# A change to a kernel

A Trainium2 kernel in raw Bass. Each change is traced through the code before it is run; then its result is given, and at the end why.

## The inputs

The reference program's inputs, by name, type and shape:

~~~text
x: float32 [8, 128, 128]
ctx_1024: float32 [8, 77, 128]
mask_1x1xSxS2_bk1: bool [1, 1, 128, 77]
L0_attn_ln_gamma: float32 [128]
L0_attn_ln_beta: float32 [128]
L0_attn_w_qkv: float32 [128, 384]
L0_attn_b_qkv: float32 [384]
L0_attn_w_out: float32 [128, 128]
L0_attn_b_out: float32 [128]
L0_xattn_Wq: float32 [128, 128]
L0_xattn_Wkv: float32 [128, 256]
L0_xattn_Wp: float32 [128, 128]
L0_xattn_bp: float32 [128]
L0_xattn_ln_g: float32 [8]
L0_xattn_ln_b: float32 [8]
L0_ffn_gate_w: float32 [8, 128]
L0_ffn_down_w: float32 [8, 64, 128]
L0_ffn_down_b: float32 [8, 64]
L0_ffn_up_w: float32 [8, 128, 64]
L0_ffn_up_b: float32 [8, 128]
L1_attn_ln_w: float32 [128]
L1_attn_ln_b: float32 [128]
L1_attn_r_w1: float32 [128, 64]
L1_attn_r_b1: float32 [64]
L1_attn_r_w2: float32 [64, 1]
L1_attn_r_b2: float32 [1]
L1_attn_Wq: float32 [128, 128]
L1_attn_bq: float32 [128]
L1_attn_Wk: float32 [128, 128]
L1_attn_bk: float32 [128]
L1_attn_Wv: float32 [128, 128]
L1_attn_bv: float32 [128]
L1_attn_Wo: float32 [128, 128]
L1_attn_bo: float32 [128]
L1_attn_in_w: float32 [128, 512]
L1_attn_conv_w: float32 [256, 4]
L1_attn_conv_b: float32 [256]
L1_attn_xproj_w: float32 [256, 40]
L1_attn_dt_w: float32 [8, 256]
L1_attn_dt_b: float32 [256]
L1_attn_A_log: float32 [256, 16]
L1_attn_Dp: float32 [256]
L1_attn_out_w: float32 [256, 128]
L1_xattn_W_q: float32 [128, 128]
L1_xattn_W_k: float32 [128, 128]
L1_xattn_W_v: float32 [128, 128]
L1_xattn_W_o: float32 [128, 128]
L1_ffn_gate_w: float32 [128, 8]
L1_ffn_Wg: float32 [8, 128, 256]
L1_ffn_Wu: float32 [8, 128, 256]
L1_ffn_Wd: float32 [8, 256, 128]
~~~

## The kernel

This version passes the check below. Parts that the changes do not touch are left out, as marked.

~~~python
from contextlib import ExitStack
import math
import numpy as np
import concourse.bass as bass
from concourse import mybir
F32 = mybir.dt.float32
BF16 = mybir.dt.bfloat16
U8 = mybir.dt.uint8
ALU = mybir.AluOpType
ACT = mybir.ActivationFunctionType
AX = mybir.AxisListType
B, T, D = 8, 128, 128
H, HD = 16, 8
G = 4
J = H // G
NU = B * G
NC = 77
VW = 32
HB = B // 2
E0, BN = 8, 64
KSEL = T // 4
TS = T - KSEL
DC, DS, DTR = 4, 16, 8
DIN = 2 * D
NH = DIN // 128
E1, IW = 8, 256
NI = IW // 128
EPS = 1e-5
MASKED = -1e30
K_PARTS = [(0, 32), (32, 64), (64, 96)] + [(n, n + 8) for n in range(96, B * H, 8)]
class Ring:
    def __init__(self, banks, full, copied, jobs):
        self.banks, self.full, self.copied, self.jobs = banks, full, copied, jobs
        self.index = {name: n for n, name in enumerate(jobs)}
        self.filled = self.emptied = 0
    def fill(self, pe, name):
        n, size = self.filled, len(self.banks)
        assert self.jobs[n] == name, (self.jobs[n], name)
        if n >= size:
            pe.wait_ge(self.copied, n - size + 1)
        self.filled += 1
        return self.banks[n % size]
    def take(self, reader, name):
        n = self.emptied
        assert self.jobs[n] == name, (self.jobs[n], name)
        reader.wait_ge(self.full, n + 1)
        self.emptied += 1
        return self.banks[n % len(self.banks)]
    def wait_copied(self, eng, *names):
        eng.wait_ge(self.copied, max(self.index[n] for n in names) + 1)
    def drain(self, pe):
        if self.filled:
            pe.wait_ge(self.copied, self.filled)
class Count:
    def __init__(self, sem):
        self.sem, self.n = sem, 0
    def then(self, ins):
        ins.then_inc(self.sem, 1)
        self.n += 1
        return self.n
class Attention:
    def __init__(self, sem, name, nk, scale, kM, V, Wo, XB, Xout, masked=False):
        self.nk, self.scale, self.kM, self.V = nk, scale, kM, V
        self.Wo, self.XB, self.Xout, self.masked = Wo, XB, Xout, masked
# ... lines 65 to 86 left out
ACT_JOBS = (["ctxT.0", "ctxT.1", "x0T.0", "x0T.1", "q1.0", "k1.0", "q1.1", "k1.1"]
# ... lines 88 to 93 left out
DVE_JOBS = (["kv.0", "kv.1", "kv.2", "kv.3", "v1.0", "v1.1", "q2.0", "q2.1"]
            + ["x2T.1", "logits8", "cT", "cexp", "up.0", "up.1", "scol"]
            + ["cumU", "va", "BC.0", "BC.1", "dposA.0", "dposA.1", "dposS.0", "dposS.1", "dl.0", "dl.1", "x5T.1", "logits6"])
def build(nc, a, out):
    ctx = ExitStack()
    with ctx:
        _build(nc, ctx, a, out)
def _build(nc, ctx, a, out):
    def sb(name, shape, dt=F32):
        return ctx.enter_context(nc.sbuf_tensor(name, shape, dt))
    def sem(name):
        return ctx.enter_context(nc.semaphore(name))
    PS = ctx.enter_context(nc.psum_tensor("PS", [128, 8, 512], F32))
    ident = sb("ident", [128, 128])
    identb = sb("identb", [128, 128], BF16)
    before = sb("before", [128, 128])
    after = sb("after", [128, 128])
# ... lines 111 to 114 left out
    part_pick = sb("part_pick", [96, 32], BF16)
    spread8 = sb("spread8", [E0, E0 * BN])
    xprojBC = sb("xprojBC", [128, NH, 3 * 2 * DS])
    earlier = sb("earlier", [8, 8, 8])
# ... lines 119 to 141 left out
    rw1 = sb("rw1", [128, D // 2]); rb1 = sb("rb1", [D // 2, 1]); rw2 = sb("rw2", [D // 2, 1]); rb2 = sb("rb2", [128, 1])
    Wqkvo4 = sb("Wqkvo4", [128, 4, D]); bqk4 = sb("bqk4", [128, 2]); bv4 = sb("bv4", [128, D])
    posbias = sb("posbias", [128, D])
    inw4 = sb("inw4", [128, 2 * DIN]); convw = sb("convw", [128, DIN, DC]); convb = sb("convb", [128, NH])
    convin = sb("convin", [128, DC, DIN])
    xprojT = sb("xprojT", [DTR, NH, 128])
    Wdt = sb("Wdt", [128, NH, DIN])
    xproj = sb("xproj", [128, NH, DTR + 2 * DS]); dtw = sb("dtw", [DTR, DIN]); dtb = sb("dtb", [128, NH])
    Alog = sb("Alog", [128, NH, DS]); Aneg = sb("Aneg", [128, NH, DS]); Dp = sb("Dp", [128, NH])
    outw4 = sb("outw4", [128, NH, D]); diagD = sb("diagD", [128, NH, 128])
    gate6 = sb("gate6", [128, E1])
    X = [sb(f"X{i}", [128, B, D]) for i in range(2)]
    XH = sb("XH", [128, B, D])
    XB = sb("XB", [128, B, D])
    xT = sb("xT", [128, B, T])
    ctxT = sb("ctxT", [128, B, NC])
    qT = sb("qT", [128, B, T])
    qG = sb("qG", [128, 2, G, T])
    big = sb("big", [128, J * B * T + B * H * VW])
# ... lines 161 to 171 left out
    R = sb("R", [128, B, D]); st = sb("st", [128, B, 6]); mv = sb("mv", [128, B, 2]); ve = sb("ve", [128, B]); rstd = sb("rstd", [128, B])
# ... lines 173 to 177 left out
    aring = Ring([0, 1, 2, 3], sem("act_bank_full"), sem("act_bank_copied"), ACT_JOBS)
# ... lines 179 to 182 left out
    def event(name):
        if name not in ev:
            ev[name] = sem(name)
        return ev[name]
# ... lines 187 to 189 left out
    def bank4(i, p=128):
        return PS[0:p, i, :].rearrange("p (b t) -> p b t", b=4)
    x_src = a["x"].rearrange("b t d -> t b d")
    def col(ap):
        return ap.rearrange("(p o) -> p o", o=1)
    def row(ap, p=128):
        return ap.rearrange("(o n) -> o n", o=1).to_broadcast([p, ap.shape[0]])
# ... lines 197 to 233 left out
    def loaded(eng, *keys):
        for k in keys:
            eng.wait_ge(ld[k], need[k])
    def load(eng, *keys):
        for k in keys:
            for dst, src in loads[k]:
                eng.dma_start(dst, src, allow_slow_non_contiguous=True).then_inc(ld[k], 16)
    W768 = B * TS
    du = untransposed[:].rearrange("p (h n) -> p h n", h=NH)
    xc = V2full[:, 0:NH * W768].rearrange("p (h n) -> p h n", h=NH)
    zs = V2full[:, NH * W768:2 * NH * W768].rearrange("p (h n) -> p h n", h=NH)
    delta = big[:, 0:2 * W768].rearrange("p (h n) -> p h n", h=NH)
    def spare(t):
        return t[:].rearrange("p b d -> p (b d)")[:, 0:W768]
    dA = [big[:, (2 + i) * W768:(3 + i) * W768] for i in range(2)] + [spare(X[0])]
    dBu = [big[:, (4 + i) * W768:(5 + i) * W768] for i in range(2)] + [spare(xT)]
    hst = [big[:, (6 + i) * W768:(7 + i) * W768] for i in range(2)] + [spare(sq)]
    hC = [big[:, (8 + i) * W768:(9 + i) * W768] for i in range(2)] + [spare(XB), spare(ctxN)]
    NDA, NDB, NHS, NHC = len(dA), len(dBu), len(hst), len(hC)
    kM2flat = kM2[:].rearrange("p j b n -> p (j b n)")
    Bsb = [kM2flat[:, i * W768:(i + 1) * W768] for i in range(2)]
    Csb = [kM2flat[:, 2 * W768:3 * W768], spare(XH)]
    sp_abs = big[:, 2 * W768:4 * W768].rearrange("p (h n) -> p h n", h=NH)
    sp_exp = big[:, 4 * W768:6 * W768].rearrange("p (h n) -> p h n", h=NH)
    sp_log = big[:, 6 * W768:8 * W768].rearrange("p (h n) -> p h n", h=NH)
    sp_relu = big[:, 8 * W768:10 * W768].rearrange("p (h n) -> p h n", h=NH)
    PADT = DC - 1 + T
    xpT = sb("xpT", [128, B, PADT])
    hrT = big[0:D // 2, 2 * B * T:3 * B * T].rearrange("p (b t) -> p b t", b=B)
    Srow = big[:, 0:B * T].rearrange("p (b t) -> p b t", b=B)
# ... lines 264 to 276 left out
    BC, BC3 = Ebflat[:, 0:W768], Ebflat[:, W768:].bitcast(BF16)[:, 0:W768]
# ... lines 278 to 305 left out
    def _(pool):
        P_ = nc.gpsimd
        def step(ins):
            pool.wait_ge(pool_step.sem, pool_step.then(ins))
        def affine(t, op, pattern, multiplier=1):
            return P_.affine_select(out=t, in_=t, compare_op=op, fill=1.0, base=0, pattern=pattern,
                                    channel_multiplier=multiplier)
# ... lines 313 to 316 left out
        step(P_.memset(eps_col[:], EPS))
        affine(ident[:], ALU.not_equal, [[-1, 128]]).then_inc(const_ready, 1)
        pool.wait_ge(const_ready, 1)
        P_.memset(identb[:], 0.0)
        P_.memset(before[:], 0.0)
# ... lines 322 to 329 left out
        def value_ones(*values):
            for v in values:
                ins = P_.memset(v[:, :, :, HD:VW], 0.0)
            step(ins)
            for v in values:
                ins = P_.memset(v[:, :, :, HD:HD + 1], 1.0)
            ins.then_inc(event("v_ones"), 1)
        powers = Count(ln_rstd)
        def rstds():
            for c in range(2):
                pool.wait_ge(ln_var, powers.n + 1)
                h = slice(c * HB, (c + 1) * HB)
                powers.then(P_.tensor_tensor(out=rstd[:, h], in0=ve[:, h], in1=neg_half[:], op=ALU.pow))
        def attention_pool(at, query_jobs, meanwhile={}, later=None):
            def queries(b):
                aring.wait_copied(pool, query_jobs[b // HB])
                if b >= 2:
                    pool.wait_ge(at.scores_ready, G * (b - 1))
                P_.tensor_tensor(out=qG[:, b % 2], in0=qT[:, b, :].rearrange("p (o t) -> p o t", o=1).to_broadcast([128, G, T]),
                                 in1=groupmask[:].rearrange("p (g o) -> p g o", o=1).to_broadcast([128, G, T]), op=ALU.mult)\
                    .then_inc(at.queries_ready, 1)
# ... lines 351 to 355 left out
            for b in range(B):
                pool.wait_ge(at.eps_ready, b + 1)
                P_.tensor_tensor(out=rstd[:, b:b + 1], in0=ve[:, b:b + 1], in1=neg_half[:, 0:1], op=ALU.pow)\
                    .then_inc(at.rstd_ready, 1)
# ... lines 360 to 363 left out
        def wide(bias):
            return bias[:].rearrange("p (o n) -> p o n", o=1).to_broadcast([128, B, D])
# ... lines 366 to 370 left out
        P_.tensor_tensor(out=spread8[:].rearrange("p (e c) -> p e c", e=E0), in0=spread8[:].rearrange("p (e c) -> p e c", e=E0),
                         in1=ident[0:E0, 0:E0].rearrange("p (e o) -> p e o", o=1).to_broadcast([E0, E0, BN]), op=ALU.mult)
# ... lines 373 to 376 left out
        def key_squares():
            dring.wait_copied(pool, "kv.3")
            P_.tensor_tensor(out=sq[0:NC], in0=qc[0:NC], in1=qc[0:NC], op=ALU.mult).then_inc(event("k_sq"), 1)
        k_parts = iter(K_PARTS)
        def key_rstds():
            if (part := next(k_parts, None)) is None:
                return
            n = slice(*part)
            pool.wait_ge(event("k_ss"), 2)
            P_.tensor_tensor(out=hr1[0:NC, n], in0=hvar[0:NC, n], in1=half_bh[0:NC, 0:n.stop - n.start], op=ALU.pow)\
                .then_inc(event("k_rstd"), 1)
        def residual1():
            loaded(pool, "x0", "x1", "a1")
            step(P_.tensor_tensor(out=XB[:], in0=X[0][:], in1=X[0][:], op=ALU.add))
            P_.tensor_tensor(out=XB[:], in0=XB[:], in1=wide(bo1), op=ALU.add).then_inc(at1.xb_ready, 1)
        def residual2():
            loaded(pool, "l2")
            P_.tensor_tensor(out=XB[:], in0=X[1][:], in1=wide(bp2), op=ALU.add).then_inc(at2.xb_ready, 1)
        pool.wait_ge(event("groupmask"), 1)
        attention_pool(at1, ("q1.0", "q1.1"), {1: key_squares, 2: residual1, 3: key_rstds, 4: key_rstds, 5: key_rstds},
                       key_rstds)
        dring.wait_copied(pool, "q2.0")
        pool.wait_ge(aring.full, aring.index["k2.1"] + 1)
        P_.tensor_tensor(out=sq[:, 0:HB], in0=qc[:, 0:HB], in1=qc[:, 0:HB], op=ALU.mult).then_inc(event("q_sq"), 1)
        pool.wait_ge(at1.x_ready, B)
        attention_pool(at2, ("q2T.0", "q2T.1"), {1: residual2})
        loaded(pool, "ssm")
        for j in range(DC):
            P_.tensor_tensor(out=convin[:, j, :], in0=inw4[:, 0:DIN], in1=convw[:, :, j], op=ALU.mult)
        for k in range(3):
            P_.tensor_copy(xprojBC[:, :, 2 * DS * k:2 * DS * (k + 1)], xproj[:, :, DTR:])
        for h in range(NH):
            ins = P_.tensor_scalar(out=diagD[:, h, :], in0=ident[:], scalar1=Dp[:, h:h + 1], scalar2=None,
                                   op0=ALU.mult)
        ins.then_inc(event("ssm_weights"), 1)
        for c in range(2):
            h = slice(c * HB, (c + 1) * HB)
            pool.wait_ge(event("ve4_ready"), c + 1)
            P_.tensor_tensor(out=rstd4[:, h], in0=ve4[:, h], in1=neg_half[:], op=ALU.pow).then_inc(event("rstd4_ready"), 1)
        for c in range(2):
            h = slice(c * HB, (c + 1) * HB)
            P_.tensor_tensor(out=rstd[:, h], in0=ve[:, h], in1=neg_half[:], op=ALU.pow).then_inc(event("rstd3_ready"), 1)
        pool.wait_ge(event("equal_scores"), 1)
        P_.tensor_tensor(out=eq, in0=eq, in1=before[:].rearrange("p (o t) -> p o t", o=1).to_broadcast([128, B, T]),
                         op=ALU.mult).then_inc(event("equal_earlier"), 1)
        value_ones(V5[:])
        aring.wait_copied(pool, "qa")
        P_.tensor_tensor(out=qGa, in0=qTa.rearrange("p (o b) k -> p o b k", o=1).to_broadcast([128, G, B, KSEL]),
                         in1=groupmask[:].rearrange("p (g o q) -> p g o q", o=1, q=1).to_broadcast([128, G, B, KSEL]),
                         op=ALU.mult).then_inc(event("qa_copies"), 1)
        for n in range(NH * DS - 1):
            s = n // NH
            pool.wait_ge(event("c_copied"), s + 1)
            pool.wait_ge(event("h_ready"), n + 1)
            if n >= NHC:
                pool.wait_ge(event("hC_used"), n - NHC + 1)
            P_.tensor_tensor(out=hC[n % NHC], in0=hst[n % NHS], in1=Csb[s % 2], op=ALU.mult)\
                .then_inc(event("hC_ready"), 1)
        rstds()
        attention_pool(at5, ("q5.0", "q5.1"))
        rstds()
    @block.scalar
    def _(act):
        A_ = nc.scalar.activation
        def step(ins):
            act.wait_ge(act_step.sem, act_step.then(ins))
        def copy_out(name, dst, view, func=ACT.Identity, **kw):
            A_(dst, view(aring.take(act, name)), func, **kw).then_inc(aring.copied, 1)
        def masked(name, dst, view, scale, shift):
            i = aring.take(act, name)
            for j in range(J):
                ins = A_(dst(j), view(i), ACT.Identity, scale=scale[:, j:j + 1],
                         **({"bias": shift[:, j:j + 1]} if shift is not None else {}))
            ins.then_inc(aring.copied, 1)
        def bank_full(i):
            return PS[:, i, :]
        def bank_ctx(i):
            return PS[:, i, 0:HB * NC].rearrange("p (b n) -> p b n", b=HB)
        def half(t, c):
            return t[:, c * HB:(c + 1) * HB, :]
        def attention_scalar(at, between):
            nk = at.nk
            for s in range(-1, NU + 16):
                if 1 <= s <= NU:
                    u = s - 1
                    act.wait_ge(at.probsT_ready, u + 1)
                    if u >= 3:
                        act.wait_ge(at.pv_done, u - 2)
                    A_(PT[0:nk, u % 3, :, :], bank4(3 + u % 2, nk), ACT.Copy).then_inc(at.probsT_copied, 1)
                if s + 1 < NU:
                    u = s + 1
                    act.wait_ge(at.shifted, u + 1)
                    A_(Eb[:, u % 3, :, 0:nk], Eb[:, u % 3, :, 0:nk], ACT.Exp, scale=at.scale).then_inc(at.exp_ready, 1)
                if s >= 6 and (s - 6) % G == 0 and (s - 6) // G < B:
                    b = (s - 6) // G
                    act.wait_ge(at.pv_done, G * b + G)
                    if b:
                        act.wait_ge(at.out_ready, b)
                    A_(outT[:], bank4(5 + b % 2), ACT.Copy).then_inc(at.outT_copied, 1)
                if s >= 12 and (s - 12) % G == 0 and (s - 12) // G < B:
                    b = (s - 12) // G
                    act.wait_ge(at.normedT_ready, b + 1)
                    if b >= 2:
                        act.wait_ge(at.proj_ready, b - 1)
                    A_(oNT[:, b % 2, :], PS[:, 7, 0:128], ACT.Copy).then_inc(at.normedT_copied, 1)
                if s in between:
                    between[s]()
        tables = iter(range(8))
        def table(func):
            k = next(tables)
            A_(table_out[:, k:k + 1], eps_col[:], func)
# ... lines 488 to 499 left out
        def x1_half():
            copy_out("x1T.0", half(xT, 0), bank4)
            copy_out("down3T", down3T[:], bank_full)
        def mixture_weights():
            copy_out("up3T", up3T[:], bank4)
            copy_out("gate3T", gate3T[:], lambda i: PS[:, i, 0:E0])
# ... lines 506 to 508 left out
        def key2_copies(c):
            masked(f"k2.{c}", lambda j: kM2[:, j, c * HB:(c + 1) * HB, :], bank_ctx, sc2, sh2)
        key2_copies(0)
        table(ACT.Sqrt)
        act.wait_ge(event("q_ss"), 1)
        A_(hr0[:], hss[:], ACT.Sqrt, scale=1.0 / HD, bias=eps_col[:]).then_inc(event("q_std"), 1)
        table(ACT.Exp)
        key2_copies(1)
# ... lines 517 to 519 left out
        dring.wait_copied(act, "logits8")
        A_(g8[:], g8[:], ACT.Exp).then_inc(event("gate3_exp"), 1)
        for c in range(2):
            for t in range(4):
# ... lines 524 to 547 left out
        W384 = HB * TS
        def conv_silu(h, c):
            copy_out(f"conv.{h}.{c}", xc[:, h, c * W384:(c + 1) * W384], lambda i: PS[:, i, 0:W384], ACT.Silu,
                     bias=convb[:, h:h + 1])
        conv_silu(0, 0)
        act.wait_ge(event("pa_shifted"), 1)
        A_(Pa, Pa, ACT.Exp, scale=1 / math.sqrt(HD)).then_inc(event("pa_exp"), 1)
        loaded(act, "ssm")
        A_(Aneg[:], Alog[:], ACT.Exp).then_inc(event("a_exp"), 1)
        conv_silu(0, 1)
        for c in range(2):
            conv_silu(1, c)
        for h in range(NH):
            for c in range(2):
                i = aring.take(act, f"delta.{h}.{c}")
                w = slice(c * W384, (c + 1) * W384)
                A_(sp_abs[:, h, w], PS[:, i, 0:W384], ACT.Abs, bias=dtb[:, h:h + 1])
                A_(sp_relu[:, h, w], PS[:, i, 0:W384], ACT.Relu, bias=dtb[:, h:h + 1]).then_inc(aring.copied, 1)
            act.wait_ge(aring.copied, aring.emptied)
            A_(sp_exp[:, h, :], sp_abs[:, h, :], ACT.Exp, scale=-1.0).then_inc(event("sp_exp"), 1)
        for h in range(NH):
            act.wait_ge(event("sp_exp"), h + 1)
            A_(sp_log[:, h, :], sp_exp[:, h, :], ACT.Ln, bias=1.0).then_inc(event("sp_log"), 1)
        table(ACT.Exp)
        for h in range(NH):
            for c in range(2):
                copy_out(f"z.{h}.{c}", zs[:, h, c * W384:(c + 1) * W384], lambda i: PS[:, i, 0:W384], ACT.Copy)
        def decay(n):
            s, h = n // NH, n % NH
            if n < NH:
                act.wait_ge(event("delta_ready"), n + 1)
            if n >= NDA:
                act.wait_ge(event("h_ready"), n - NDA + 1)
            A_(dA[n % NDA].rearrange("p (b t) -> p b t", b=B)[:, :, 1:TS],
               delta[:, h, :].rearrange("p (b t) -> p b t", b=B)[:, :, 1:TS],
               ACT.Exp, scale=Aneg[:, h, s:s + 1]).then_inc(event("dA_ready"), 1)
        def copy_spread(s, ready, copied, bank, dst):
            act.wait_ge(event(ready), s + 1)
            A_(dst[s % 2].rearrange("p (c n) -> p c n", c=2), PS[:, bank:bank + 2, 0:W384], ACT.Copy)\
                .then_inc(event(copied), 1)
        for s in range(DS):
            if s >= 2:
                act.wait_ge(event("dBu_ready"), NH * (s - 1))
            copy_spread(s, "b_ready", "b_copied", 4, Bsb)
            if s == 0:
                for h in range(NH):
                    decay(h)
            if s >= 2:
                act.wait_ge(event("hC_ready"), NH * (s - 1))
            copy_spread(s, "c_ready", "c_copied", 6, Csb)
            if s:
                for h in range(NH):
                    decay(NH * s + h)
        A_(zs[:], zs[:], ACT.Silu).then_inc(event("z_ready"), 1)
        for c in range(2):
            copy_out(f"x4T.{c}", half(xT, c), bank4)
        for c in range(2):
            copy_out(f"q5.{c}", half(qT, c), bank4)
        attention_scalar(at5, {NU + 5: lambda: copy_out("x5T.0", half(xT, 0), bank4)})
        for k in range(E1 * NI * 2):
            if k == NI * 2:
                dring.wait_copied(act, "logits6")
                A_(aff[:], aff[:], ACT.Exp).then_inc(event("aff_exp"), 1)
            act.wait_ge(event("gate_ready"), k + 1)
            if k >= 4:
                act.wait_ge(event("hidden_ready"), k - 3)
            A_(silu6[k % 4], PS[:, k % 2, :], ACT.Silu).then_inc(event("silu_ready"), 1)
    @block.vector
    def _(dve):
        V_ = nc.vector
        def step(ins):
            dve.wait_ge(dve_step.sem, dve_step.then(ins))
        def take(name):
            return dring.take(dve, name)
        def bank_full(i, p=128, n=512):
            return PS[0:p, i, 0:n]
        def half(t, c):
            return t[:, c * HB:(c + 1) * HB, :]
        var_sent = Count(ln_var)
        def norm_stats(src, c):
            for b in range(c * HB, (c + 1) * HB):
                ins = V_.bn_stats(st[:, b, :], src[:, b, :])
            step(ins)
            for b in range(c * HB, (c + 1) * HB):
                ins = V_.bn_aggr(mv[:, b, :], st[:, b, :])
            step(ins)
            var_sent.then(V_.tensor_scalar(ve[:, c * HB:(c + 1) * HB], mv[:, c * HB:(c + 1) * HB, 1], EPS, None, ALU.add))
        def norm_apply(src, dst, done, c):
            norm_apply.taken += 1
            dve.wait_ge(ln_rstd, norm_apply.taken)
            for b in range(c * HB, (c + 1) * HB):
                ins = V_.tensor_scalar(dst[:, b, :], src[:, b, :], mv[:, b, 0:1], rstd[:, b:b + 1],
                                       ALU.subtract, ALU.mult)
            ins.then_inc(event(done), 1)
        norm_apply.taken = 0
        def centre(W, k):
            w = W.rearrange("p (h d) -> p h d", h=H)
            step(V_.tensor_reduce(wmean[:, k, :], w, axis=AX.X, op=ALU.add))
            step(V_.tensor_scalar(wmean[:, k, :], wmean[:, k, :], 1.0 / HD, None, ALU.mult))
            return V_.tensor_tensor(w, w, wmean[:, k, :].rearrange("p (h o) -> p h o", o=1).to_broadcast([128, H, HD]),
                                    ALU.subtract)
        def head_sums(rows, squares, sums):
            dve.wait_ge(event(squares), 1)
            V_.tensor_reduce(hss[0:rows], sq[0:rows].rearrange("p b (h d) -> p (b h) d", d=HD), axis=AX.X,
                             op=ALU.add).then_inc(event(sums), 1)
            dve.wait_ge(event(sums), 1)
            V_.tensor_scalar(hvar[0:rows], hss[0:rows], 1.0 / HD, EPS, ALU.mult, ALU.add).then_inc(event(sums), 1)
            dve.wait_ge(event(sums), 2)
        def head_scale(rows, rstds, done):
            V_.tensor_tensor(sq[0:rows].rearrange("p b (h d) -> p (b h) d", d=HD),
                             qc[0:rows].rearrange("p b (h d) -> p (b h) d", d=HD),
                             rstds[0:rows].rearrange("p (n o) -> p n o", o=1).to_broadcast([rows, B * H, HD]),
                             ALU.mult).then_inc(event(done), 1)
        def attention_vector(at, between):
            nk = at.nk
            def scores(u):
                return PS[:, u % 3, 0:J * nk].rearrange("p (j k) -> p j k", j=J)
# ... lines 665 to 671 left out
                def row_of(lag):
                    b = (s - lag) // G
                    return b if s >= lag and (s - lag) % G == 0 and b < B else None
# ... lines 675 to 721 left out
        def wide(v, shape):
            return v.rearrange("p (b o) -> p b o", o=1).to_broadcast(shape)
# ... lines 724 to 748 left out
        def weights2():
            loaded(dve, "l2")
            centre(Wq2[:], 1).then_inc(event("w2_centred"), 1)
            step(V_.tensor_reduce(dmask[:], ident[:].rearrange("p (h d) -> p d h", d=HD), axis=AX.X, op=ALU.add))
            step(V_.tensor_tensor(gbpick[:], gbrow2[:], dmask[:].rearrange("p (o d) -> p o d", o=1).to_broadcast([128, 2, HD]),
                                  ALU.mult))
            step(V_.tensor_reduce(gb2[:], gbpick[:], axis=AX.X, op=ALU.add))
            V_.tensor_scalar(sc2[:], headmask[:], gb2[:, 0:1], None, ALU.mult)
            V_.tensor_scalar(sh2[:], headmask[:], gb2[:, 1:2], None, ALU.mult).then_inc(event("small2"), 1)
        def weights5():
            loaded(dve, "l5")
            V_.tensor_scalar(maskneg[:], mask8[:], MASKED, None, ALU.mult)
            step(V_.tensor_reduce(nmasked[:], mask8[:], axis=AX.X, op=ALU.add))
            step(V_.tensor_scalar(anykey[:], nmasked[:], float(NC), None, ALU.is_lt))
        def key_variances():
            head_sums(NC, "k_sq", "k_ss")
# ... lines 765 to 876 left out
        W384 = HB * TS
        for c in range(2):
            V_.tensor_copy(BC[:, c * W384:(c + 1) * W384], PS[0:96, take(f"BC.{c}"), 0:W384]).then_inc(dring.copied, 1)
        dve.wait_ge(dring.copied, dring.emptied)
        step(V_.tensor_copy(BCh, BC))
# ... lines 882 to 884 left out
        V_.tensor_copy(BC3[32:64], BCm[32:64])
        V_.tensor_tensor(BC3[64:96], BC[64:96], BCm[64:96], ALU.subtract).then_inc(event("bc_parts"), 1)
        dve.wait_ge(event("a_exp"), 1)
        V_.tensor_scalar(Aneg[:], Aneg[:], -1.0, None, ALU.mult)
# ... lines 889 to 906 left out
        for h in range(NH):
            dve.wait_ge(event("delta_ready"), h + 1)
            V_.tensor_tensor(du[:, h, :], delta[:, h, :], xc[:, h, :], ALU.mult).then_inc(event("du_ready"), 1)
        def scan(m):
            dve.wait_ge(event("dBu_ready"), m + 1)
            dve.wait_ge(event("dA_ready"), m + 1)
            if m >= NHS:
                dve.wait_ge(event("hC_ready"), m - NHS + 1)
            V_.tensor_tensor_scan(hst[m % NHS], dA[m % NDA], dBu[m % NDB], 0.0, ALU.mult, ALU.add)\
                .then_inc(event("h_ready"), 1)
        for n in range(NH * DS):
            s, h = n // NH, n % NH
            dve.wait_ge(event("b_copied"), s + 1)
            if n < NH:
                dve.wait_ge(event("du_ready"), n + 1)
            if n >= NDB:
                dve.wait_ge(event("h_ready"), n - NDB + 1)
            V_.tensor_tensor(dBu[n % NDB], du[:, h, :], Bsb[s % 2], ALU.mult).then_inc(event("dBu_ready"), 1)
            if n >= 1:
                scan(n - 1)
        scan(NH * DS - 1)
        n = NH * DS - 1
        dve.wait_ge(event("c_copied"), DS)
        dve.wait_ge(event("h_ready"), n + 1)
        dve.wait_ge(event("hC_used"), n - NHC + 1)
        V_.tensor_tensor(hC[n % NHC], hst[n % NHS], Csb[(DS - 1) % 2], ALU.mult).then_inc(event("last_hC_ready"), 1)
        V_.tensor_reduce(oaT.rearrange("p n (c q) -> p (n c) q", c=4), oa_heads.rearrange("p (b j) q -> p b q j", j=J),
                         axis=AX.X, op=ALU.add).then_inc(event("oaT_ready"), 1)
        dve.wait_ge(event("z_ready"), 1)
        for h in range(NH):
            dve.wait_ge(event("hC_used"), NH * (DS - 1) + h + 1)
            V_.tensor_tensor(xc[:, h, :].rearrange("p (c n) -> p c n", c=2), PS[:, 2 * h:2 * h + 2, 0:W384],
                             zs[:, h, :].rearrange("p (c n) -> p c n", c=2), ALU.mult).then_inc(event("y_gated"), 1)
        loaded(dve, "bc4")
        for c in range(2):
            V_.tensor_tensor(dpos[TS:T, c * HB:(c + 1) * HB, :],
                             PS[TS:T, take(f"dposA.{c}"), :].rearrange("p (b n) -> p b n", b=HB),
                             posbias[TS:T, :].rearrange("p (o n) -> p o n", o=1).to_broadcast([KSEL, HB, D]),
                             ALU.add).then_inc(dring.copied, 1)
        for c in range(2):
            V_.tensor_copy(dpos[0:TS, c * HB:(c + 1) * HB, :],
                           PS[0:TS, take(f"dposS.{c}"), :].rearrange("p (b n) -> p b n", b=HB)).then_inc(dring.copied, 1)
# ... lines 949 to 956 left out
        attention_vector(at5, {})
        V_.tensor_copy(half(xT, 1), bank4(take("x5T.1"))).then_inc(dring.copied, 1)
        dve.wait_ge(at5.x_ready, B)
        for e in range(E1 + 1):
# ... lines 961 to 997 left out
    def _(pe):
        M_ = nc.tensor.matmul
        def fill(ring, name):
            return ring.fill(pe, name)
        def half(t, c):
            return t[:, c * HB:(c + 1) * HB, :]
        def flat(ap):
            return ap.rearrange("p b t -> p (b t)")
        def transposes(name, srcs, rows, cols, ring=aring):
            i = fill(ring, name)
            for k, src in enumerate(srcs):
                ins = nc.tensor.transpose(PS[0:cols, i, k * rows:(k + 1) * rows], src, ident[0:rows, 0:rows])
            ins.then_inc(ring.full, 1)
        def product(ring, name, lhsT, rhs, rows=128, cols=512):
            i = fill(ring, name)
            M_(PS[0:rows, i, 0:cols], lhsT, rhs, start=True, stop=True).then_inc(ring.full, 1)
        def row_products(ring, name, lhsTs, rhs, rows=128, width=D):
            i = fill(ring, name)
            for k, lhsT in enumerate(lhsTs):
                ins = M_(PS[0:rows, i, k * width:(k + 1) * width], lhsT, rhs, start=True, stop=True)
            ins.then_inc(ring.full, 1)
        def transposed_half(stage, c, X_, ready, per_half, ring=aring):
            pe.wait_ge(ready, per_half * (c + 1))
            transposes(f"{stage}.{c}", [X_[:, b, :] for b in range(c * HB, (c + 1) * HB)], 128, 128, ring)
        def x_transposed(stage, X_, ready, per_half):
            for c in range(2):
                transposed_half(stage, c, X_, ready, per_half)
        def attention_tensor(at, between):
# ... lines 1026 to 1028 left out
            for s in range(-2, NU + 16):
# ... lines 1030 to 1042 left out
                def row_of(lag):
                    b = (s - lag) // G
                    return b if s >= lag and (s - lag) % G == 0 and b < B else None
# ... lines 1046 to 1050 left out
                if (b := row_of(11)) is not None:
                    pe.wait_ge(at.normed, b + 1)
                    if b:
                        pe.wait_ge(at.residual_ready, b)
                    nc.tensor.transpose(PS[:, 7, 0:128], oN[:, b % 2, :], ident[:]).then_inc(at.normedT_ready, 1)
                if (b := row_of(13)) is not None:
                    pe.wait_ge(at.normedT_copied, b + 1)
# ... lines 1058 to 1098 left out
        def x1_half():
            transposed_half("x1T", 0, X[1], at1.x_ready, HB)
            loaded(pe, "l3")
            transposes("down3T", [down3[:, k, :] for k in range(4)], 128, 128)
        def mixture_weights():
            transposes("up3T", [up3[:, 2 * k:2 * k + 2, :].rearrange("p e c -> p (e c)") for k in range(4)], 128, 128)
            transposes("gate3T", [gate3[:]], E0, 128)
# ... lines 1106 to 1118 left out
        def hidden(c, ts):
            if c:
                dring.wait_copied(pe, "x2T.1")
            else:
                aring.wait_copied(pe, "x2T.0")
            for t in ts:
                product(aring, f"hid.{t}.{c}", down3T[:, t * 128:(t + 1) * 128], half(xT, c))
# ... lines 1126 to 1132 left out
        i = fill(dring, "cT")
        nc.tensor.transpose(PS[0:8, i, 0:8], c8[:], ident[0:8, 0:8]).then_inc(dring.full, 1)
        dring.wait_copied(pe, "cT")
        i = fill(dring, "cexp")
# ... lines 1137 to 1189 left out
        W384 = HB * TS
# ... lines 1191 to 1198 left out
        for c in range(2):
            transposes(f"permT.{c}", [Perm[:, b, :] for b in range(c * HB, (c + 1) * HB)], 128, 128)
        def conv(h, c):
            i = fill(aring, f"conv.{h}.{c}")
            for j in range(DC):
                ins = M_(PS[:, i, 0:W384], convin[:, j, 128 * h:128 * h + 128],
                         xpT[:, c * HB:(c + 1) * HB, j:j + TS], start=(j == 0), stop=(j == DC - 1))
            ins.then_inc(aring.full, 1)
# ... lines 1207 to 1217 left out
        for c in range(2):
            conv(1, c)
        aring.wait_copied(pe, "conv.1.1")
        pe.wait_ge(event("pa_shifted"), 1)
        for c in range(2):
# ... lines 1223 to 1240 left out
                    ins = M_(PS[32 * g:32 * g + 32, 4 + c, n * 128:(n + 1) * 128].rearrange("p (j q) -> p j q", j=J),
                             va[r, n, 32 * g:32 * g + 32], PaT[r, 8 * g + 4 * n:8 * g + 4 * n + 4, :], start=True, stop=True)
        ins.then_inc(event("oa_ready"), 1)
        for h in range(NH):
            for c in range(2):
                product(aring, f"z.{h}.{c}", inw4[:, DIN + 128 * h:DIN + 128 * h + 128],
                        xpT[:, c * HB:(c + 1) * HB, DC - 1:DC - 1 + TS], cols=W384)
        pe.wait_ge(event("oa_masked"), 1)
        pe.wait_ge(event("bc_parts"), 1)
        def y_start():
            aring.drain(pe)
            for h in range(NH):
                for c in range(2):
                    M_(PS[:, 2 * h + c, 0:W384], diagD[:, h, :], xc[:, h, c * W384:(c + 1) * W384], start=True, stop=False)
        def spread(s):
            for k, (copied, ready) in enumerate((("b_copied", "b_ready"), ("c_copied", "c_ready"))):
                if s:
                    pe.wait_ge(event(copied), s)
                for c in range(2):
                    ins = M_(PS[:, 4 + 2 * k + c, 0:W384], part_pick[:, DS * k + s:DS * k + s + 1].to_broadcast([96, 128]),
                             BC3[:, c * W384:(c + 1) * W384], start=True, stop=True)
                ins.then_inc(event(ready), 1)
        def accumulate(s):
            for h in range(NH):
                n = NH * s + h
                if n < NH * DS - 1:
                    pe.wait_ge(event("hC_ready"), n + 1)
                else:
                    pe.wait_ge(event("last_hC_ready"), 1)
                for c in range(2):
                    ins = M_(PS[:, 2 * h + c, 0:W384], ident[:], hC[n % NHC][:, c * W384:(c + 1) * W384], start=False,
                             stop=(s == DS - 1))
                ins.then_inc(event("hC_used"), 1)
        for s in range(DS):
            spread(s)
            if s == 0:
                y_start()
            if s >= 2:
                accumulate(s - 2)
        accumulate(DS - 2)
        accumulate(DS - 1)
        pe.wait_ge(event("b_copied"), DS)
        pe.wait_ge(event("c_copied"), DS)
        pe.wait_ge(event("oaT_ready"), 1)
        for c in range(2):
            i = fill(dring, f"dposA.{c}")
            for b4 in range(HB):
                ins = M_(PS[TS:T, i, b4 * D:(b4 + 1) * D], oaT[:, c, 32 * b4:32 * b4 + 32], Wqkvo4[:, 3, :],
                         start=True, stop=True)
            ins.then_inc(dring.full, 1)
        pe.wait_ge(event("y_gated"), NH)
        for c in range(2):
            i = fill(dring, f"dposS.{c}")
            for b4 in range(HB):
                b = c * HB + b4
                for h in range(NH):
                    ins = M_(PS[0:TS, i, b4 * D:(b4 + 1) * D], xc[:, h, b * TS:(b + 1) * TS], outw4[:, h, :],
                             start=(h == 0), stop=(h == NH - 1))
            ins.then_inc(dring.full, 1)
        for c in range(2):
# ... lines 1301 to 1310 left out
        def gate_up(e, c):
            for i in range(NI):
                n = e * NI * 2 + NI * c + i
                if n >= 2:
                    pe.wait_ge(event("silu_ready"), n - 1)
                M_(PS[:, n % 2, :], Wg6[:, e, i * 128:(i + 1) * 128], half(xT, c), start=True, stop=True)\
                    .then_inc(event("gate_ready"), 1)
                if n >= 2:
                    pe.wait_ge(event("hidden_ready"), n - 1)
                M_(PS[:, 2 + n % 2, :], Wu6[:, e, i * 128:(i + 1) * 128], half(xT, c), start=True, stop=True)\
                    .then_inc(event("up_ready"), 1)
        def first_expert():
            pe.wait_ge(experts_loaded, 3 * 16)
            aring.drain(pe)
            gate_up(0, 0)
# ... lines 1326 to 1332 left out
        def down(e):
            for c in range(2):
                if 2 * e + c >= 4:
                    pe.wait_ge(event("summed"), B * (e - 2) + HB * (c + 1))
                pe.wait_ge(event("hidden_ready"), NI * 2 * (e + 1))
                for b4 in range(HB):
                    b = c * HB + b4
                    for i in range(NI):
                        ins = M_(PS[:, 4 + (2 * e + c) % 4, b4 * D:(b4 + 1) * D], hidE[e % 2][:, i, b * T:(b + 1) * T],
                                 Wd6[:, NI * e + i, :], start=(i == 0), stop=(i == NI - 1))
                ins.then_inc(event("down_ready"), 1)
# ... lines 1344 to 1350 left out
_INS = [
# ... lines 1352 to 1360 left out
_SHAPE = (B, T, D)
def kernel(**inputs):
# ... lines 1363 to 1366 left out
    for name in _INS:
# ... lines 1368 to 1371 left out
        args[name] = nc.dram_tensor(f"in_{name}", x.shape, mybir.dt.from_np(x.dtype), kind="ExternalInput").ap()
    out = nc.dram_tensor("out_x", _SHAPE, F32, kind="ExternalOutput").ap()
# ... lines 1374 to 1376 left out
~~~

## The check

Each version is built for the chip and then run in the instruction-level simulator with its race detector on. The run must end, and the outputs must be finite and agree with the reference within bounds. A version can fail by a data race, a semaphore race, a deadlock, NaN or inf, wrong values, a read of memory that it has not written, or a refusal by the build. The simulator fills memory that was never written with NaN and refuses most reads of bytes that still belong to an earlier tile. The race detector takes semaphore waits and drains, with what follows from them, as order. Queue order serves between TensorE's matmuls and transposes, except in the row-tile case below; on another engine it does not order a compute instruction's write after an earlier compute instruction's read, whatever the distance. It also counts as data races, when nothing orders them, two engines on one PSUM bank and 32-partition quadrant, reads included; two matmuls from different row tiles of one tiling mode into one bank and quadrant; and two Pool instructions in which different Q7 cores both read or both write the same 16 partitions, the cores being counted from each operand's start partition. A wait on an engine's compute instruction covers its earlier compute instructions. Most reads of SBUF or PSUM bytes last written under another tensor's name are refused, padding included.

## Change 1, to the kernel above

~~~diff
--- before.py
+++ after.py
@@ -148,7 +148,7 @@
     Wdt = sb("Wdt", [128, NH, DIN])
     xproj = sb("xproj", [128, NH, DTR + 2 * DS]); dtw = sb("dtw", [DTR, DIN]); dtb = sb("dtb", [128, NH])
     Alog = sb("Alog", [128, NH, DS]); Aneg = sb("Aneg", [128, NH, DS]); Dp = sb("Dp", [128, NH])
-    outw4 = sb("outw4", [128, NH, D]); diagD = sb("diagD", [128, NH, 128])
+    outw4 = sb("outw4", [128, NH, D])
     gate6 = sb("gate6", [128, E1])
     X = [sb(f"X{i}", [128, B, D]) for i in range(2)]
     XH = sb("XH", [128, B, D])
@@ -246,12 +246,15 @@
     def spare(t):
         return t[:].rearrange("p b d -> p (b d)")[:, 0:W768]
     dA = [big[:, (2 + i) * W768:(3 + i) * W768] for i in range(2)] + [spare(X[0])]
-    dBu = [big[:, (4 + i) * W768:(5 + i) * W768] for i in range(2)] + [spare(xT)]
+    PSflat = PS[:].rearrange("p k n -> p (k n)")
+    ypieces = [(0, 0, 512), (0, 512, 768), (1, 0, 256), (1, 256, 768)]
+    SPREAD = 3
+    dBu = [PSflat[:, 5 * 512 + i * W768:5 * 512 + (i + 1) * W768] for i in range(2)]
     hst = [big[:, (6 + i) * W768:(7 + i) * W768] for i in range(2)] + [spare(sq)]
     hC = [big[:, (8 + i) * W768:(9 + i) * W768] for i in range(2)] + [spare(XB), spare(ctxN)]
     NDA, NDB, NHS, NHC = len(dA), len(dBu), len(hst), len(hC)
     kM2flat = kM2[:].rearrange("p j b n -> p (j b n)")
-    Bsb = [kM2flat[:, i * W768:(i + 1) * W768] for i in range(2)]
+    xD = kM2flat[:, 0:2 * W768]
     Csb = [kM2flat[:, 2 * W768:3 * W768], spare(XH)]
     sp_abs = big[:, 2 * W768:4 * W768].rearrange("p (h n) -> p h n", h=NH)
     sp_exp = big[:, 4 * W768:6 * W768].rearrange("p (h n) -> p h n", h=NH)
@@ -404,10 +407,7 @@
         for j in range(DC):
             P_.tensor_tensor(out=convin[:, j, :], in0=inw4[:, 0:DIN], in1=convw[:, :, j], op=ALU.mult)
         for k in range(3):
-            P_.tensor_copy(xprojBC[:, :, 2 * DS * k:2 * DS * (k + 1)], xproj[:, :, DTR:])
-        for h in range(NH):
-            ins = P_.tensor_scalar(out=diagD[:, h, :], in0=ident[:], scalar1=Dp[:, h:h + 1], scalar2=None,
-                                   op0=ALU.mult)
+            ins = P_.tensor_copy(xprojBC[:, :, 2 * DS * k:2 * DS * (k + 1)], xproj[:, :, DTR:])
         ins.then_inc(event("ssm_weights"), 1)
         for c in range(2):
             h = slice(c * HB, (c + 1) * HB)
@@ -424,6 +424,10 @@
         P_.tensor_tensor(out=qGa, in0=qTa.rearrange("p (o b) k -> p o b k", o=1).to_broadcast([128, G, B, KSEL]),
                          in1=groupmask[:].rearrange("p (g o q) -> p g o q", o=1, q=1).to_broadcast([128, G, B, KSEL]),
                          op=ALU.mult).then_inc(event("qa_copies"), 1)
+        aring.wait_copied(pool, "conv.1.1")
+        for h in range(NH):
+            P_.tensor_scalar(out=xD[:, h * W768:(h + 1) * W768], in0=xc[:, h, :], scalar1=Dp[:, h:h + 1], scalar2=None,
+                             op0=ALU.mult).then_inc(event("xD_ready"), 1)
         for n in range(NH * DS - 1):
             s = n // NH
             pool.wait_ge(event("c_copied"), s + 1)
@@ -581,23 +585,18 @@
             A_(dA[n % NDA].rearrange("p (b t) -> p b t", b=B)[:, :, 1:TS],
                delta[:, h, :].rearrange("p (b t) -> p b t", b=B)[:, :, 1:TS],
                ACT.Exp, scale=Aneg[:, h, s:s + 1]).then_inc(event("dA_ready"), 1)
-        def copy_spread(s, ready, copied, bank, dst):
-            act.wait_ge(event(ready), s + 1)
-            A_(dst[s % 2].rearrange("p (c n) -> p c n", c=2), PS[:, bank:bank + 2, 0:W384], ACT.Copy)\
-                .then_inc(event(copied), 1)
+        for h in range(NH):
+            decay(h)
         for s in range(DS):
-            if s >= 2:
-                act.wait_ge(event("dBu_ready"), NH * (s - 1))
-            copy_spread(s, "b_ready", "b_copied", 4, Bsb)
-            if s == 0:
-                for h in range(NH):
-                    decay(h)
+            if s + 1 < DS:
+                decay(NH * (s + 1))
+            act.wait_ge(event("c_ready"), s + 1)
             if s >= 2:
                 act.wait_ge(event("hC_ready"), NH * (s - 1))
-            copy_spread(s, "c_ready", "c_copied", 6, Csb)
-            if s:
-                for h in range(NH):
-                    decay(NH * s + h)
+            A_(Csb[s % 2].rearrange("p (c n) -> p c n", c=2), PS[:, SPREAD:SPREAD + 2, 0:W384], ACT.Copy)\
+                .then_inc(event("c_copied"), 1)
+            if s + 1 < DS:
+                decay(NH * (s + 1) + 1)
         A_(zs[:], zs[:], ACT.Silu).then_inc(event("z_ready"), 1)
         for c in range(2):
             copy_out(f"x4T.{c}", half(xT, c), bank4)
@@ -914,17 +913,19 @@
                 dve.wait_ge(event("hC_ready"), m - NHS + 1)
             V_.tensor_tensor_scan(hst[m % NHS], dA[m % NDA], dBu[m % NDB], 0.0, ALU.mult, ALU.add)\
                 .then_inc(event("h_ready"), 1)
-        for n in range(NH * DS):
-            s, h = n // NH, n % NH
-            dve.wait_ge(event("b_copied"), s + 1)
-            if n < NH:
-                dve.wait_ge(event("du_ready"), n + 1)
-            if n >= NDB:
-                dve.wait_ge(event("h_ready"), n - NDB + 1)
-            V_.tensor_tensor(dBu[n % NDB], du[:, h, :], Bsb[s % 2], ALU.mult).then_inc(event("dBu_ready"), 1)
-            if n >= 1:
-                scan(n - 1)
-        scan(NH * DS - 1)
+        for s in range(DS):
+            dve.wait_ge(event("b_ready"), s + 1)
+            for h in range(NH):
+                n = NH * s + h
+                if s == 0:
+                    dve.wait_ge(event("du_ready"), h + 1)
+                if n >= NDB:
+                    dve.wait_ge(event("h_ready"), n - NDB + 1)
+                V_.tensor_tensor(dBu[n % NDB].rearrange("p (c n) -> p c n", c=2),
+                                 du[:, h, :].rearrange("p (c n) -> p c n", c=2),
+                                 PS[:, SPREAD:SPREAD + 2, 0:W384], ALU.mult).then_inc(event("dBu_ready"), 1)
+            for h in range(NH):
+                scan(NH * s + h)
         n = NH * DS - 1
         dve.wait_ge(event("c_copied"), DS)
         dve.wait_ge(event("h_ready"), n + 1)
@@ -933,10 +934,11 @@
         V_.tensor_reduce(oaT.rearrange("p n (c q) -> p (n c) q", c=4), oa_heads.rearrange("p (b j) q -> p b q j", j=J),
                          axis=AX.X, op=ALU.add).then_inc(event("oaT_ready"), 1)
         dve.wait_ge(event("z_ready"), 1)
-        for h in range(NH):
-            dve.wait_ge(event("hC_used"), NH * (DS - 1) + h + 1)
-            V_.tensor_tensor(xc[:, h, :].rearrange("p (c n) -> p c n", c=2), PS[:, 2 * h:2 * h + 2, 0:W384],
-                             zs[:, h, :].rearrange("p (c n) -> p c n", c=2), ALU.mult).then_inc(event("y_gated"), 1)
+        xc_flat, zs_flat = (t.rearrange("p h n -> p (h n)") for t in (xc, zs))
+        for k in range(3):
+            n = slice(512 * k, 512 * k + 512)
+            dve.wait_ge(event("hC_used"), NH * (DS - 1) + (1 if k == 0 else NH))
+            V_.tensor_tensor(xc_flat[:, n], PSflat[:, n], zs_flat[:, n], ALU.mult).then_inc(event("y_gated"), 1)
         loaded(dve, "bc4")
         for c in range(2):
             V_.tensor_tensor(dpos[TS:T, c * HB:(c + 1) * HB, :],
@@ -1247,40 +1249,49 @@
                         xpT[:, c * HB:(c + 1) * HB, DC - 1:DC - 1 + TS], cols=W384)
         pe.wait_ge(event("oa_masked"), 1)
         pe.wait_ge(event("bc_parts"), 1)
+        def y_piece(h, lo, hi):
+            return PSflat[:, h * W768 + lo:h * W768 + hi]
         def y_start():
-            aring.drain(pe)
-            for h in range(NH):
-                for c in range(2):
-                    M_(PS[:, 2 * h + c, 0:W384], diagD[:, h, :], xc[:, h, c * W384:(c + 1) * W384], start=True, stop=False)
-        def spread(s):
-            for k, (copied, ready) in enumerate((("b_copied", "b_ready"), ("c_copied", "c_ready"))):
-                if s:
-                    pe.wait_ge(event(copied), s)
-                for c in range(2):
-                    ins = M_(PS[:, 4 + 2 * k + c, 0:W384], part_pick[:, DS * k + s:DS * k + s + 1].to_broadcast([96, 128]),
-                             BC3[:, c * W384:(c + 1) * W384], start=True, stop=True)
-                ins.then_inc(event(ready), 1)
-        def accumulate(s):
-            for h in range(NH):
-                n = NH * s + h
-                if n < NH * DS - 1:
-                    pe.wait_ge(event("hC_ready"), n + 1)
-                else:
-                    pe.wait_ge(event("last_hC_ready"), 1)
-                for c in range(2):
-                    ins = M_(PS[:, 2 * h + c, 0:W384], ident[:], hC[n % NHC][:, c * W384:(c + 1) * W384], start=False,
-                             stop=(s == DS - 1))
-                ins.then_inc(event("hC_used"), 1)
+            pe.wait_ge(event("xD_ready"), NH)
+            for k in range(3):
+                M_(PS[:, k, :], ident[:], xD[:, k * 512:(k + 1) * 512], start=True, stop=False)
+        def spread_B(s):
+            if s:
+                pe.wait_ge(event("c_copied"), s)
+            spread(DS * 0 + s, "b_ready")
+        def spread_C(s):
+            pe.wait_ge(event("dBu_ready"), NH * (s + 1))
+            spread(DS * 1 + s, "c_ready")
+        def spread(r, ready):
+            for c in range(2):
+                ins = M_(PS[:, SPREAD + c, 0:W384], part_pick[:, r:r + 1].to_broadcast([96, 128]),
+                         BC3[:, c * W384:(c + 1) * W384], start=True, stop=True)
+            ins.then_inc(event(ready), 1)
+        def accumulate(s, h):
+            n = NH * s + h
+            if n < NH * DS - 1:
+                pe.wait_ge(event("hC_ready"), n + 1)
+            else:
+                pe.wait_ge(event("last_hC_ready"), 1)
+            for k, lo, hi in ypieces:
+                if k == h:
+                    ins = M_(y_piece(h, lo, hi), ident[:], hC[n % NHC][:, lo:hi], start=False,
+                             stop=(s == DS - 1 and (h, lo) != (0, 512)))
+            ins.then_inc(event("hC_used"), 1)
+        aring.drain(pe)
         for s in range(DS):
-            spread(s)
+            spread_B(s)
             if s == 0:
                 y_start()
-            if s >= 2:
-                accumulate(s - 2)
-        accumulate(DS - 2)
-        accumulate(DS - 1)
-        pe.wait_ge(event("b_copied"), DS)
+            else:
+                accumulate(s - 1, 0)
+            spread_C(s)
+            if s:
+                accumulate(s - 1, 1)
+        for h in range(NH):
+            accumulate(DS - 1, h)
         pe.wait_ge(event("c_copied"), DS)
+        pe.wait_ge(event("h_ready"), NH * DS)
         pe.wait_ge(event("oaT_ready"), 1)
         for c in range(2):
             i = fill(dring, f"dposA.{c}")
@@ -1288,7 +1299,7 @@
                 ins = M_(PS[TS:T, i, b4 * D:(b4 + 1) * D], oaT[:, c, 32 * b4:32 * b4 + 32], Wqkvo4[:, 3, :],
                          start=True, stop=True)
             ins.then_inc(dring.full, 1)
-        pe.wait_ge(event("y_gated"), NH)
+        pe.wait_ge(event("y_gated"), 3)
         for c in range(2):
             i = fill(dring, f"dposS.{c}")
             for b4 in range(HB):
~~~

### Trace

1. Hunks in order.
   - `diagD` (SBUF) is dropped.
   - `dBu` moves to two PSUM slots. `PSflat`, `ypieces` and `SPREAD = 3` appear. `Bsb` goes, and `xD` takes `kM2flat[:, 0:2*W768]`.
   - Pool: the `diagD` ops go, and `ssm_weights` moves to the last `tensor_copy`.
   - Pool: two `xD` products are added, with semaphore `xD_ready`.
   - ACT: the B copies go, C copies read banks 3 and 4, and decays are interleaved.
   - DVE: the loop goes per state, reading B from PSUM. `y_gated` now has three increments.
   - PE: y sits in banks 0 to 2, `spread_B`/`spread_C` share banks 3 and 4, and `aring.drain` comes earlier. A wait on `h_ready` 32 is added, and `y_gated` is waited at 3.

2. Bank map. W768 = 8·96 = 768 and W384 = 384.
   - y is flat 0..1536, exactly banks 0, 1, 2.
   - Spread uses banks 3 and 4, columns 0..384.
   - `dBu[0]` is 2560..3328 (bank 5, and bank 6 columns 0..256). `dBu[1]` is 3328..4096 (bank 6 columns 256..512, and bank 7). It ends at 8·512 = 4096, in bounds.
   - y pieces in flat columns are 0..512 (bank 0), 512..768 (bank 1), 768..1024 (bank 1) and 1024..1536 (bank 2). No matmul crosses a bank or exceeds 512 columns.

3. Do the accumulation bits hold with two halves in bank 1? `y_start` writes each of banks 0 to 2 whole with `start=True`, and every later piece has `start=False`. By the Trainium skill's PSUM page, `first_mm` clears only its own bank, so spreads into banks 3 and 4 leave y alone. In bank 1 the final stop falls on (1,0,256), issued after (0,512,768), which has stop False. The PSUM page says `last_mm` has no observable effect. Layout: `xD[:, k*512:...]` is flat h·768+n, the same as `y_piece`. Values agree: D·x plus the sum of hC.

4. Operands. The dBu multiply reads `du` in SBUF and banks 3 and 4, and writes fp32 to PSUM. The scan reads `dA` in SBUF and `dBu` in PSUM. The gate reads y and `zs`. Each has one PSUM tensor input and 4-byte writes. Pool's new op touches only SBUF (`xD`, `xc`, `Dp`), and every operand starts at partition 0, so core shares match. ACT reads PSUM and writes SBUF.

5. First trips for deadlock.
   - PE: drain; `spread_B(0)` gives b_ready 1; `y_start` waits xD_ready 2; `spread_C(0)` waits dBu_ready 2.
   - DVE s=0: b_ready 1, du_ready 1 and 2, dBu 0 and 1; then scans 0 and 1, needing dA_ready 1 and 2.
   - ACT: decay 0, 1, 2 (2 < NDA = 3, so no h_ready wait), c_ready 1, copy C0, then decay(3) waits h_ready 1.
   - PE s=1: c_copied 1, `spread_B(1)`, `accumulate(0,0)` on hC_ready 1. Pool n=0 needs c_copied 1 and h_ready 1. Then `spread_C(1)` waits dBu_ready 4.
   - DVE s=1: n=2 waits h_ready 1 and n=3 waits h_ready 2, both done. scan(3) needs dA_ready 4 and hC_ready 1. All are reachable.

6. Middle trip s=7 and last s=15.
   - ACT at 7: decay(16) waits h_ready 14 (scan 13), then c_ready 8 and hC_ready 12. PE reaches `spread_C(7)` after `accumulate(6,0)` on hC_ready 13. Pool n=12 needs c_copied 7, h_ready 13 and hC_used 9, and 12 accumulates are done. Closed.
   - At 15: dBu 30 and 31 wait h_ready 29 and 30. decay(30) and decay(31) were issued at ACT s=14. `accumulate(14,0)` waits hC_ready 29; pool n=28 waits hC_used 25 with 28 done. The final DVE product waits hC_used 28, and PE has counted 30 by `accumulate(14,1)`. `last_hC_ready` then releases the last piece. No cycle.

7. Can the drain before `spread_B(0)` block? It waits for z copies, which ACT issues before its first decay. They hang on sp_exp and sp_log, not on any spread. `xD_ready` hangs on `aring.wait_copied(pool, "conv.1.1")`. Pool's `qa_copies` and `ssm_weights` come earlier in its queue, so the copies that need them are not held up. Closed.

8. Banks 3 and 4 alternate between DVE and ACT readers. `spread_C(s)` waits `dBu_ready` 2(s+1), so both DVE reads are complete. `spread_B(s+1)` waits `c_copied` s+1, so ACT's read is complete. DVE's next read waits b_ready, raised after that. Every handover passes through PE. Bank 3 was an `aring` bank, and the drain precedes its first spread; its `copied` count also covers the earlier Abs reads. Bank 4 follows `oa_masked` and `bc_parts`.

9. Who else holds banks 5 to 7 at the first DVE write? The oa matmuls used 4 to 7, and other readers could be `dring` jobs. In the old text PE wrote 4 to 7 at s=0 after these same two waits, with none between B and C. b_ready 1 comes after those waits and, being a later PE instruction, covers PE's older writes. DVE's own older reads reach it through `bc_parts` and `oa_masked`. At the end `pe.wait_ge(event("h_ready"), NH * DS)` covers scan 31's read before `dposA`, and `c_copied` 16 covers banks 3 and 4.

10. Reuse of dBu, hst, dA, Csb. dBu n waits h_ready n−1, i.e. scan n−2, correct for two slots. Scan m waits hC_ready m−2 for three hst slots. decay n waits h_ready n−2 for three dA slots. C copy s waits hC_ready 2(s−1), so readers of state s−2 are finished. hC keeps four slots by hC_used.

11. Removing `b_ready` before decay: what did it order? Decays 0 and 1 wait delta_ready, which follows DVE's work after sp_log, and sp_log follows ACT's waits on sp_exp; the old sp_abs reads are thus complete. decay(2) writes `X[0]` earlier than before. PE readers up to the z products are covered through z copies and delta_ready's chain. DVE readers before delta_ready are covered. Column 0 of dA is set in unprinted lines and is not altered. `zs` Silu still follows its z copies via drain, b_ready, dBu_ready and c_ready.

12. `xD`: do its writes meet old readers? kM2 is read by PE in attention 2, before the conv products; conv.1.1 copied implies those are over. `xc` is complete by the same wait. DVE overwrites `xc` only after hC_used 31, which follows `y_start`, hence Pool's read. `Csb[0]` begins at 1536, where xD ends. One doubt stays: lines 264 to 276 are left out, and an alias there into `kM2flat` still live between conv.1.1 and `oa_masked` would now be hit. Nothing printed shows one.

13. The gate. k=0 waits hC_used 31: bank 0 is final, while PE's h=1 pieces write banks 1 and 2 only. k=1 and 2 wait 32, the full count. PE waits `y_gated` 3. The `dposA` fill needs no new y wait provided its banks avoid 0 to 2, and the old y already held 0 to 3 at that point. Later `aring` fills come after this.

14. `ssm_weights` on Pool's last copy covers the convin products before it. No printed use of `b_copied`, `Bsb` or `diagD` remains.

15. Weighing: no fault was followed to a failure. The riskiest new access is DVE's dBu write into banks 5 to 7, closed by `dve.wait_ge(event("b_ready"), s + 1)` behind PE's `bc_parts` and `oa_masked` waits, and at the end by the `h_ready` 32 wait. Next is the earlier write into kM2, whose remaining doubt lies in unprinted aliases. The forecast is a pass.

Verdict before the run: it passes the check (chance of passing: 80 in 100).

### Result

The version passed the check. It also gave the right result on a Trainium2 chip.

## Why change 1 passed

A near version failed with a data race:

~~~text
PsumBankConflict: PSUM bank conflict (core 0): DVE READ(PS) and the earlier PE WRITE(PS) both use PSUM bank 1, partitions 0-31, and nothing orders them: the earlier instruction is PE instruction #1102 and engine DVE is only synchronized with PE instructions through #1101.
Prior Instruction I-4927 :  PE Matmult wait:S[last_hC_ready]>=1 out=[dt.float32@PS_set+768:[[4096, 128], [1, 256]]] in=[dt.float32@ctxN_set:[[1024, 128], [1, 256]], dt.float32@ident_set:[[128, 128], [1, 128]]] start_tensor_calc=False stop_tensor_calc=True tile_size=(128, 128) tile_position=(0, 0) 
[cut]
~~~

From that version to this one:

~~~diff
--- before.py
+++ after.py
@@ -935,8 +935,9 @@
                          axis=AX.X, op=ALU.add).then_inc(event("oaT_ready"), 1)
         dve.wait_ge(event("z_ready"), 1)
-        for h in range(NH):
-            dve.wait_ge(event("hC_used"), NH * (DS - 1) + h + 1)
-            V_.tensor_tensor(xc[:, h, :], PSflat[:, h * W768:(h + 1) * W768], zs[:, h, :], ALU.mult)\
-                .then_inc(event("y_gated"), 1)
+        xc_flat, zs_flat = (t.rearrange("p h n -> p (h n)") for t in (xc, zs))
+        for k in range(3):
+            n = slice(512 * k, 512 * k + 512)
+            dve.wait_ge(event("hC_used"), NH * (DS - 1) + (1 if k == 0 else NH))
+            V_.tensor_tensor(xc_flat[:, n], PSflat[:, n], zs_flat[:, n], ALU.mult).then_inc(event("y_gated"), 1)
         loaded(dve, "bc4")
         for c in range(2):
@@ -1299,5 +1300,5 @@
                          start=True, stop=True)
             ins.then_inc(dring.full, 1)
-        pe.wait_ge(event("y_gated"), NH)
+        pe.wait_ge(event("y_gated"), 3)
         for c in range(2):
             i = fill(dring, f"dposS.{c}")
~~~

The tightest place is the final gate. y now lies flat over banks 0 to 2 in 768-column halves, so bank 1 holds columns 512 to 768 of h=0 and 0 to 256 of h=1. In the near version the first gate waited for `hC_used` 31 and read `PSflat[:, h * W768:(h + 1) * W768]`, flat 0 to 768, which reaches into bank 1. The PE matmul behind `last_hC_ready` then writes `PS_set+768`, 256 columns, also bank 1. The message names that pair: PE #1102 is unordered, and DVE is synchronized only through #1101, likely the last h=0 piece, whose increment makes 31. The columns are disjoint, but the bank and quadrant are the same.

Here the gate goes by bank. `(1 if k == 0 else NH)` lets only bank 0 (flat 0 to 512) start at 31, and the pending h=1 pieces write banks 1 and 2. Banks 1 and 2 wait for 32, after every accumulate. `pe.wait_ge(event("y_gated"), 3)` matches the three increments, so `dposS` reads a finished `xc`.

The rule is in the message and the check, and the Trainium skill's PSUM page states it too: order is owed per bank and quadrant, not per address. The old layout gave each h its own banks, `PS[:, 2 * h:2 * h + 2, 0:W384]`, so waiting per h was enough there.

The trace in hindsight. The forecast was right. Step 13 decided it: bank 0 is final at `hC_used` 31, the h=1 pieces write only banks 1 and 2, and k=1 and k=2 wait for 32. Step 2's bank map supports it. Step 15 ranks the `dBu` write into banks 5 to 7 as riskiest, while the near run failed at the gate. Steps 9 and 13 leaned on the unprinted `dring` bank list, step 11 on the unprinted `delta_ready` chain, and step 12 left open an alias into `kM2flat` in left-out lines. The pass settles these for the simulator, and the chip run gave the right result.

To carry over. When a PSUM result is repacked so that two accumulated halves share a bank, check that a reader released after one half touches no bank the other half's matmuls still write, even at disjoint columns.
